# A change to a kernel

A Trainium2 kernel in raw Bass. Each change is traced through the code before it is run; then its result is given, and at the end why.

## The inputs

From the reference program:

~~~python
kernel_name = 'mk_cond_seq_d2_seqx_r4_622d43'
~~~

The reference program's inputs, by name, type and shape:

~~~text
x: float32 [8, 256, 512]
itok_B_17_1546: int32 [8]
itok_B_1_2: int32 [8]
_lenS: int32 [8]
L0_cond_Wq: float32 [512, 512]
L0_cond_Wk: float32 [512, 512]
L0_cond_Wv: float32 [512, 512]
L0_cond_Wp: float32 [512, 512]
L0_cond_bp: float32 [512]
L0_cond_cW1: float32 [512, 2048]
L0_cond_cb1: float32 [2048]
L0_cond_cW2: float32 [2048, 512]
L0_cond_cb2: float32 [512]
L0_cond_mW1: float32 [1024, 2048]
L0_cond_mb1: float32 [2048]
L0_cond_mW2: float32 [2048, 512]
L0_cond_mb2: float32 [512]
L1_cond_W_down: float32 [3, 512, 256]
L1_cond_b_down: float32 [3, 256]
L1_cond_W_up: float32 [3, 256, 512]
L1_cond_b_up: float32 [3, 512]
L1_cond_ln_w: float32 [3, 512]
L1_cond_ln_b: float32 [3, 512]
~~~

## The kernel

This version passes the check below. Parts that the changes do not touch are left out, as marked.

~~~python
from contextlib import ExitStack
import concourse.bass as bass
from concourse import mybir
F32 = mybir.dt.float32
F32R = mybir.dt.float32r
I32 = mybir.dt.int32
ACT = mybir.ActivationFunctionType
ALU = mybir.AluOpType
AX_X = mybir.AxisListType.X
P = 128
LN_EPS = 1e-5
KB = 1024
def build(nc, x, codes, experts, Wq, Wk, Wv, Wp, bp, cW1, cb1, cW2, cb2, mW1, mb1, mW2, mb2,
          W_down, b_down, W_up, b_up, ln_w, ln_b, out):
    B, T, V = x.shape
    H = cW1.shape[1]
    E, _, BN = W_down.shape
    SEQ = 2
    TB = SEQ * T
    NB = B // SEQ
    NBAT = NB // 2
# ... lines 22 to 26 left out
    NQ = H // (2 * P)
    QB = 3 * NQ
    RB = 2 * NQ
    EW = KT * BN
    x_rows = x.rearrange("b t v -> (b t) v")
    out_rows = out.rearrange("b t v -> (b t) v")
    cw1 = cW1.rearrange("(k p) n -> p k n", p=P)
    mw1 = mW1.rearrange("(k p) n -> p k n", p=P)
    cw2 = cW2.rearrange("(c p) n -> p c n", p=P)
    mw2 = mW2.rearrange("(c p) n -> p c n", p=P)
    square = [w.rearrange("(k p) n -> p k n", p=P) for w in (Wq, Wk, Wv, Wp)]
    down_v = W_down.rearrange("e (k p) n -> p (e k) n", p=P)
    up_v = W_up.rearrange("e (k p) n -> p (e k) n", p=P)
    bdown_v = b_down.rearrange("e (m p) -> (e m) p", p=P)
    row_of = lambda a: a.rearrange("(o b) -> o b", o=1)
    ln_v = (ln_w, ln_b)
    bup_v = b_up.rearrange("e (k p) -> (e k) p", p=P)
# ... lines 44 to 49 stand in the diff
    for _, n in BIAS:
        offs.append(at_row)
        at_row += n // P
    NROW = at_row
    BP, CB1, CB2, MB1, MB2 = offs
    with ExitStack() as ctx:
        sb = lambda name, shape, dt=F32: ctx.enter_context(nc.sbuf_tensor(name, shape, dt))
        sem = lambda name: ctx.enter_context(nc.semaphore(name))
        arena = sb("arena", [P, 220 * 256])
        base = nc.sbuf_base - 220 * KB
        at = lambda name, off, shape, dt=F32: nc.alloc_sbuf_tensor_at(name, shape, dt, offset=base + off)
        X0, Y0, W1H, W1R, W2R, SB0, ACC0, R0, S0 = (k * KB for k in (0, 56, 112, 144, 152, 160, 184, 200, 216))
        ident = sb("ident", [P, P])
        bias = sb("bias", [P, NROW])
# ... lines 64 to 79 left out
        stat = sb("stat", [P, TT, 6])
        mv = sb("mv", [P, TT, 2])
        veps = sb("veps", [P, TT])
        rstd = sb("rstd", [P, TT])
        mhalf = sb("mhalf", [P, TT])
        ssum = sb("ssum", [P, 2 * TT])
        nmean = sb("nmean", [P, 2 * TT])
        ssq = sb("ssq", [P, 2 * TT])
        warm = sb("warm", [P, 1])
        ta_hi = at("ta_hi", X0, [P, 7, 2, TB], F32R)
        ta_lo = at("ta_lo", X0 + 28 * KB, [P, 7, 2, TB], F32R)
        tc_hi = at("tc_hi", Y0, [P, 7, 2, TB], F32R)
        tc_lo = at("tc_lo", Y0 + 28 * KB, [P, 7, 2, TB], F32R)
        hid_hi = [at(f"hid_hi{i}", o, [P, 2, 2, 2, TB], F32R) for i, o in enumerate((Y0, X0))]
# ... lines 94 to 101 stand in the diff
        w2_raw = at("w2_raw", W2R, [P, 2, 2, V])
        sbc = at("sbc", SB0, [P, 3, 4, TB])
        acc = at("acc", ACC0, [P, KT, 2 * TB])
        xf = at("xf", R0, [P, 2, KT, TB])
        xs = at("xs", W1H + 16 * KB, [P, 2, KT, TB])
        x_hi = at("x_hi", X0, [P, 2, KT, TB], F32R)
        x_lo = at("x_lo", X0 + 16 * KB, [P, 2, KT, TB], F32R)
        y_hi = [at(f"y_hi{i}", o, [P, KT, TB], F32R) for i, o in enumerate((X0 + 32 * KB, Y0 + 32 * KB))]
        y_lo = [at(f"y_lo{i}", o, [P, KT, TB], F32R) for i, o in enumerate((X0 + 40 * KB, Y0 + 40 * KB))]
        probs = at("probs", X0 + 48 * KB, [P, 2, TT, T])
        aw_hi = [at(f"aw_hi{i}", Y0 + o * KB, [P, KT * V], F32R) for i, o in enumerate((0, 16))]
        aw_lo = [at(f"aw_lo{i}", Y0 + o * KB, [P, KT * V], F32R) for i, o in enumerate((8, 24))]
        pT_hi = [at(f"pT_hi{i}", o, [P, SEQ, TS * T], F32R) for i, o in enumerate((Y0 + 48 * KB, SB0))]
        pT_lo = [at(f"pT_lo{i}", o, [P, SEQ, TS * T], F32R) for i, o in enumerate((Y0 + 52 * KB, SB0 + 4 * KB))]
        vv_hi = [at(f"vv_hi{i}", o, [P, TT, V], F32R) for i, o in enumerate((W1H, SB0 + 8 * KB))]
        vv_lo = [at(f"vv_lo{i}", o, [P, TT, V], F32R) for i, o in enumerate((W1H + 8 * KB, SB0 + 16 * KB))]
        ao = at("ao", ACC0, [P, 2, KT, TB])
        x_raw = at("x_raw", W2R, [P, TT, V])
        sjunk = at("sjunk", X0 + 24 * KB, [P, 5, 2, V])
        t_f = at("t_f", W2R, [P, 2, 2, TB])
        wq_raw = at("wq_raw", W1R, [P, KT, V])
        wk_raw = at("wk_raw", Y0 + 32 * KB, [P, KT, V])
        wv_raw = at("wv_raw", ACC0, [P, KT, V])
        wp_raw = at("wp_raw", ACC0 + 8 * KB, [P, KT, V])
        wt_hi = [at(f"wt_hi{i}", X0 + 16 * i * KB, [P, KT, V], F32R) for i in range(3)]
        wt_lo = [at(f"wt_lo{i}", X0 + (16 * i + 8) * KB, [P, KT, V], F32R) for i in range(3)]
        wp_hi = at("wp_hi", SB0, [P, KT, V], F32R)
        wp_lo = at("wp_lo", SB0 + 8 * KB, [P, KT, V], F32R)
        bias_rows = at("bias_rows", SB0 + 16 * KB, [P, P])
        e_raw = [at(f"e_raw{k}", o, [P, 2, EW]) for k, o in enumerate((W1R, W2R, X0 + 48 * KB))]
        pair = lambda name, off, shape, size: (at(name + "h", off, shape, F32R), at(name + "l", off + size * KB, shape, F32R))
        e_at = {o: pair(f"e{k}", o, [P, SEQ, EW], 8) for k, o in enumerate((SB0, R0, Y0, Y0 + 16 * KB))}
        e_dn = [e_at[o] for o in (SB0, SB0, R0, SB0)]
        e_up = [e_at[o] for o in (R0, R0, Y0, Y0 + 16 * KB)]
        xp = [pair(f"xp{k}", o, [P, KT, TB], 8) for k, o in enumerate((W1H, Y0, Y0 + 32 * KB, W1H))]
        h3 = [pair(f"h3{k}", o, [P, MT, TB], 4) for k, o in enumerate((X0 + 48 * KB, X0 + 32 * KB, W1H + 16 * KB,
                                                                      SB0 + 16 * KB))]
        gel = [at(f"gel{k}", o, [P, MT, TB]) for k, o in enumerate((S0, X0 + 40 * KB, W1H + 24 * KB, S0))]
        ln_p = [at(f"ln_p{k}", o, [P, SEQ, 2, V]) for k, o in enumerate((W2R, Y0, Y0 + 48 * KB, X0))]
        def z_tile(pp, t):
            return acc[:, t, pp * TB:(pp + 1) * TB]
        ps = [ctx.enter_context(nc.psum_tensor(f"bank{i}", [P, 512], F32)) for i in range(8)]
# ... lines 144 to 150 stand in the diff
        w2_in = [sem(f"w2_in{s}") for s in range(2)]
        e_in = [[sem(f"e_in{t}_{s}") for s in range(2)] for t in range(3)]
        pre_in = [sem(f"pre_in{s}") for s in range(3)]
        pre_out = [sem(f"pre_out{s}") for s in range(3)]
        ln_in = [sem(f"ln_in{s}") for s in range(2)]
        stored = [sem(f"stored{s}") for s in range(2)]
        wtr_mm, fold_mm, bias_mm, v_mm, s_mm, pT_mm, down_mm, up_mm, l2_mm = (sem(n) for n in (
            "wtr_mm", "fold_mm", "bias_mm", "v_mm", "s_mm", "pT_mm", "down_mm", "up_mm",
            "l2_mm"))
        tr_mm, y_mm, pv_mm, x_h, ao_done = ([sem(f"{n}{k}") for k in range(KT)] for n in ("tr_mm", "y_mm", "pv_mm", "x_h", "ao_done"))
        z_done = [sem(f"z_done{p}") for p in range(2)]
        p1_mm, p2_mm, p3_mm, p4_mm, p5_mm, p6_mm, p7_mm = (sem(f"p{i}_mm") for i in range(1, 8))
        wtr_hi, wp_h, fold_hi, y_h, v_h, pT_h, exp_done, w1_h1, w1_h2, w2_h, e_h, xp_h, h3_h, t_hi = (
            sem(n) for n in ("wtr_hi", "wp_h", "fold_hi", "y_h", "v_h", "pT_h", "exp_done", "w1_h1",
                             "w1_h2", "w2_h", "e_h", "xp_h", "h3_h", "t_hi"))
        wtr_lo, wp_l, fold_lo, x_l, y_l, v_l, pT_l, w1_l1, w1_l2, w2_l, e_l, xp_l, h3_l, t_lo = (
            sem(n) for n in ("wtr_lo", "wp_l", "fold_lo", "x_l", "y_l", "v_l", "pT_l", "w1_l1", "w1_l2", "w2_l",
                             "e_l", "xp_l", "h3_l", "t_lo"))
        s1_done, s2_done, s5_done, c11_done, c12_done, c22_done, c21_done = (sem(n) for n in (
            "s1_done", "s2_done", "s5_done", "c11_done", "c12_done", "c22_done", "c21_done"))
        g_done = {k: sem(f"g{k}_done") for k in ("11", "12", "22", "21")}
        hid_h = {k: sem(f"hid_h{k}") for k in ("11", "12", "22", "21")}
        hid_l = {k: sem(f"hid_l{k}") for k in ("11", "12", "22", "21")}
        s_step, t_step, evac, resid_done, clip_done = (sem(n) for n in (
            "s_step", "t_step", "evac", "resid_done", "clip_done"))
        consts, iotas, ident_ready, bias_ready, ids_step, ids_ready, cb_step = (sem(n) for n in (
            "consts", "iotas", "ident_ready", "bias_ready", "ids_step", "ids_ready", "cb_step"))
        max_done, nmax_done, rinv_done, probs_done = (sem(n) for n in (
            "max_done", "nmax_done", "rinv_done", "probs_done"))
        sum_done, nmean_done, ssq_done = sem("sum_done"), sem("nmean_done"), sem("ssq_done")
        st_done, ag_done, ve_done, rstd_done, z_cent = (sem(n) for n in (
            "st_done", "ag_done", "ve_done", "rstd_done", "z_cent"))
# ... lines 183 to 188 stand in the diff
        T_NO = {n: k for k, n in enumerate(T_ORDER)}
        W_NO = {n: k for k, n in enumerate(("A11", "A12", "S1", "S2", "A22", "S3", "S4"))}
        BANKS = ((4, 5, 3), (0, 1, 2))
        TR_BANK, Y_BANK, S_BANK, V_BANK = (0, 0, 0, 4), (4, 4, 4, 0), (0, 0, 0, 4), (4, 4, 0, 4)
        E_STAGE = ((0, 0, 0, 0, 0, 0, 0, 0), (0, 0, 1, 1, 2, 2, 0, 0))
        E_LANDS = ((1, 1, 2, 2, 3, 3, 4, 4), (5, 5, 1, 1, 1, 1, 6, 6))
        E_RANK = ((0, 1, 2, 3, 4, 5, 6, 7), (0, 1, 4, 5, 2, 3, 6, 7))
        TILE = {"11": (0, 0, 0), "12": (0, 1, 1), "22": (1, 1, 2), "21": (1, 0, 3)}
        def mm3(dst, w_h, w_l, a_h, a_l, start, stop, **kw):
            nc.tensor.matmul(dst, w_l, a_h, start=start, stop=False, **kw)
            nc.tensor.matmul(dst, w_h, a_h, start=False, stop=False, **kw)
            return nc.tensor.matmul(dst, w_h, a_l, start=False, stop=stop, **kw)
        raws = ((wq_raw, wq_in), (wk_raw, wk_in), (wv_raw, wv_in))
# ... lines 202 to 206 left out
        def pe_prologue(pe):
# ... lines 208 to 210 left out
            def weight_tile(c):
# ... lines 212 to 216 left out
                for k in range(KT):
                    last = nc.tensor.transpose(ps[4 + c % 4][:, k * P:(k + 1) * P], src[:, k, d * P:(d + 1) * P],
                                               ident[:, :])
                last.then_inc(wtr_mm, 1)
            def fold_scores(d):
                pe.wait_ge(wtr_lo, 2 * d + 2)
                for m in range(KT):
                    last = mm3(ps[m][:, :], wt_hi[0][:, d, m * P:(m + 1) * P], wt_lo[0][:, d, m * P:(m + 1) * P],
                               wt_hi[1][:, d, :], wt_lo[1][:, d, :], d == 0, d == KT - 1)
                    if d == KT - 1:
                        last.then_inc(fold_mm, 1)
            def fold_values(m):
                for k in range(KT):
# ... lines 230 to 232 left out
                    last = mm3(ps[4 + m][:, :], wt_hi[2][:, k, m * P:(m + 1) * P], wt_lo[2][:, k, m * P:(m + 1) * P],
                               wp_hi[:, k, :], wp_lo[:, k, :], k == 0, k == KT - 1)
                last.then_inc(fold_mm, 1)
# ... lines 236 to 255 left out
        def pe_tr(pe, n, tiles=range(4)):
            pe.wait_ge(x_in, 16 * (n + 1))
            for k in (3, 0, 1, 2) if n == 2 else tiles:
# ... lines 259 to 267 left out
                for t in range(TT):
                    last = nc.tensor.transpose(ps[TR_BANK[n] + k][:, t * P:(t + 1) * P],
                                               x_raw[:, t, k * P:(k + 1) * P], ident[:, :])
                last.then_inc(tr_mm[k], 1)
        def pe_y(pe, n):
# ... lines 273 to 278 left out
            for k in range(KT):
# ... lines 280 to 282 left out
                for j in (2, 3, 0, 1) if n == 3 else range(KT):
# ... lines 284 to 292 left out
                    last = mm3(ps[Y_BANK[n] + j][:, :], aw_hi[0][:, w], aw_lo[0][:, w], x_hi[:, i, k, :],
                               x_lo[:, i, k, :], k == 0, k == KT - 1)
                    if k == KT - 1:
                        last.then_inc(y_mm[j], 1)
        def pe_scores(pe, n):
            i = n % 2
            pe.wait_ge(y_l, 4 * n + 4)
            for t in range(TT):
# ... lines 301 to 305 left out
                elif n == 2:
                    pe.wait_ge(y_l, 12 + (2, 3, 0, 1).index(t) + 1)
# ... lines 308 to 312 left out
                for k in range(KT):
                    last = mm3(ps[S_BANK[n] + t][:, 0:T], y_hi[i][:, k, t * P:(t + 1) * P],
                               y_lo[i][:, k, t * P:(t + 1) * P], x_hi[:, i, k, seq], x_lo[:, i, k, seq],
                               k == 0, k == KT - 1)
                last.then_inc(s_mm, 1)
        def pe_values(pe, n):
# ... lines 319 to 324 left out
            for t in range(TT):
# ... lines 326 to 334 left out
                for k in range(KT):
                    last = mm3(ps[V_BANK[n] + t][:, :], x_hi[:, i, k, t * P:(t + 1) * P],
                               x_lo[:, i, k, t * P:(t + 1) * P], aw_hi[1][:, k * V:(k + 1) * V],
                               aw_lo[1][:, k * V:(k + 1) * V], k == 0, k == KT - 1)
                last.then_inc(v_mm, 1)
        def pe_probs_T(pe, n):
            i = n % 2
            for b in range(SEQ):
# ... lines 343 to 347 left out
                for u in range(TS):
                    for s in range(TS):
                        last = nc.tensor.transpose(ps[2 * i + b][:, u * T + s * P:u * T + (s + 1) * P],
                                                   probs[:, i, b * TS + s, u * P:(u + 1) * P], ident[:, :])
                last.then_inc(pT_mm, 1)
        def pe_attend(pe, n):
            i = n % 2
            bank0 = 0 if i else 4
            for b in range(SEQ):
                pe.wait_ge(pT_l, 2 * n + b + 1)
                for e in range(KT):
# ... lines 359 to 362 left out
                    for u in range(TS):
                        w = b * TS + u
                        last = mm3(ps[bank0 + e][:, b * T:(b + 1) * T], vv_hi[i][:, w, e * P:(e + 1) * P],
                                   vv_lo[i][:, w, e * P:(e + 1) * P], pT_hi[i][:, b, u * T:(u + 1) * T],
                                   pT_lo[i][:, b, u * T:(u + 1) * T], u == 0, u == TS - 1)
                    if b == SEQ - 1:
                        last.then_inc(pv_mm[e], 1)
# ... lines 370 to 391 left out
        def pe_down(pe, n, parts=(0, 1)):
# ... lines 393 to 395 left out
            for m in parts:
# ... lines 397 to 404 left out
                for s in range(SEQ):
                    pe.wait_ge(e_l, 8 * bb + E_RANK[bb][4 * pp + s] + 1)
                    for k in range(KT):
# ... lines 408 to 410 left out
                        last = mm3(ps[b0 + m][:, s * T:(s + 1) * T], d_hi[:, s, w], d_lo[:, s, w],
                                   p_hi[:, k, s * T:(s + 1) * T], p_lo[:, k, s * T:(s + 1) * T],
                                   k == 0, k == KT - 1)
                last.then_inc(down_mm, 1)
        def pe_up(pe, n):
# ... lines 416 to 436 left out
            for t in range(TT):
                s, tok = t // TS, slice(t * P, (t + 1) * P)
                pe.wait_ge(e_l, 8 * bb + E_RANK[bb][4 * pp + 2 + s] + 1)
                for m in range(MT):
                    w = slice(m * V, (m + 1) * V)
                    last = mm3(ps[b0 + t][:, :], t_hi3[:, m, tok], t_lo3[:, m, tok], u_hi[:, s, w],
                               u_lo[:, s, w], False, True, skip_group_check=True)
                last.then_inc(up_mm, 1)
        def pe_mlp(pe, b):
            def l1(i, bank, w, t, start):
                hi, lo = (tc_hi, tc_lo) if phase_of(i) == 2 else (ta_hi, ta_lo)
                which = phase_of(i) // 2
                if i in (0, 1, 2 * NQ, 2 * NQ + 1):
                    pe.wait_ge(t_lo, 14 * b + 7 * which + T_NO[t] + 1)
                for k in range(2):
                    last = mm3(ps[BANKS[i % 2][bank]][:, :], w1_hi[i % 2][:, W_NO[w], k, :],
                               w1_lo[i % 2][:, W_NO[w], k, :], hi[:, T_NO[t], k, :], lo[:, T_NO[t], k, :],
# ... lines 454 to 462 stand in the diff
                        pe.wait_ge(ao_done[0], 2 * b + 1 + i)
                    l1(i, 0, "A11", "B11", True).then_inc(p1_mm, 1)
                elif which == 2:
                    if i >= 2:
                        pe.wait_ge(c11_done, g - 1)
                    else:
# ... lines 469 to 475 stand in the diff
                        pe.wait_ge(ao_done[3 - i], 2 * b + 2)
                    l1(i, 2, "S1", "T1", True).then_inc(p5_mm, 1)
                else:
                    pe.wait_ge(s1_done, g + 1)
                    l1(i, 0, "S2", "T2", False).then_inc(p6_mm, 1)
# ... lines 481 to 487 stand in the diff
                    pe.wait_ge(c22_done, g + 1)
# ... lines 489 to 495 stand in the diff
                r = l2_of(b, i)
                reg, slot = phase_of(i) // 2, r % 2
                t, j = divmod(k, KT)
                if k == 0:
                    pe.wait_ge(w2_l, r + 1)
                    pe.wait_ge(hid_l["11"], r + 1)
                    pe.wait_ge(hid_l["21"], r + 1)
                elif k == KT:
                    pe.wait_ge(hid_l["12"], r + 1)
                    pe.wait_ge(hid_l["22"], r + 1)
                if 8 * (r - RB * b) + k >= 2:
                    pe.wait_ge(evac, 8 * r + k - 1)
                else:
                    pe.wait_ge(ao_done[2 + k], 2 * b + 1)
                for c in range(2):
                    w = slice(j * P, (j + 1) * P)
                    last = mm3(ps[6 + k % 2][:, :], w2_hi[reg][:, slot, c, w], w2_lo[reg][:, slot, c, w],
                               hid_hi[reg][:, slot, c, t, :], hid_lo[reg][:, slot, c, t, :], c == 0, c == 1)
                last.then_inc(l2_mm, 1)
# ... lines 515 to 517 left out
            for it in range(2, QB + 2):
                new, old, dn = it < QB, 2 <= it - 1 < QB, has_l2(it - 2)
                for step, which in enumerate((1, 2, 7, 5, 6, 4, 3)):
# ... lines 521 to 529 left out
                if dn:
                    l2(it - 2, 7)
        def pe_program(pe):
            pe_prologue(pe)
            for b in range(NBAT):
                pe_attention(pe, b)
                pe_mlp(pe, b)
            pe_down(pe, 2 * NBAT - 2)
            pe_down(pe, 2 * NBAT - 1)
            pe_up(pe, 2 * NBAT - 2)
            pe_up(pe, 2 * NBAT - 1)
        def act_copy(dst, src):
            return nc.scalar.activation(dst, src, ACT.Copy)
        def raw_blocks(i):
# ... lines 544 to 554 stand in the diff
                    for e in range(KT):
                        act.wait_ge(pv_mm[e], 2 * b + 1)
                elif b:
                    act.wait_ge(p3_mm, QB * b)
                    act.wait_ge(xd_out, 32 * b)
# ... lines 560 to 573 stand in the diff
            act.wait_ge(w2_in[r % 2], 16 * (r // 2) + 16)
            if r % RB >= 2:
                act.wait_ge(l2_mm, 8 * (r - 1))
            if i >= NQ:
                act.wait_ge(p3_mm, quad(b, 2 * NQ))
            act_copy(w2_hi[phase_of(i) // 2][:, r % 2, :, :], w2_raw[:, r % 2, :, :]).then_inc(w2_h, 1)
        def act_slot_free(act, b, i, key):
            j = i - 3
            if j < 0:
                return
            if phase_of(j) == 1:
                act.wait_ge(pre_out[j % 3], 16 * pre_count(b, j))
            else:
                act.wait_ge(hid_l[key], l2_of(b, j) + 1)
        def act_s(act, b, i, which):
            g = quad(b, i)
            landed, bank, tile, key, done = {1: (p1_mm, 0, 0, "11", s1_done), 2: (p6_mm, 0, 1, "12", s2_done),
# ... lines 591 to 605 left out
        def act_c21_copy(act, b, i):
            act_slot_free(act, b, i, "21")
            act.wait_ge(p4_mm, quad(b, i) + 1)
            act_copy(sbc[:, i % 3, 3, :], ps[BANKS[i % 2][0]][:, :]).then_inc(c21_done, 1)
        def act_gelu(act, b, i, key):
            g, r = quad(b, i), l2_of(b, i)
# ... lines 612 to 615 left out
            if key == "21" and phase_of(i) == 0:
                act_slot_free(act, b, i, key)
                act.wait_ge(p4_mm, g + 1)
                last = nc.scalar.activation(dst, ps[BANKS[i % 2][0]][:, :], ACT.Gelu, **kw)
                last.then_inc(c21_done, 1)
                act.wait_ge(c21_done, g + 1)
                return
            act.wait_ge({"11": c11_done, "12": c12_done, "22": c22_done, "21": c21_done}[key], g + 1)
            nc.scalar.activation(dst, dst, ACT.Gelu, **kw).then_inc(g_done[key], 1)
        def act_hid(act, b, i, key):
            r = l2_of(b, i)
            c, t, tile = TILE[key]
            reg = phase_of(i) // 2
            if key != "21" or reg:
                act.wait_ge(g_done[key], gelu_count(b, i, key))
            if r % NQ >= 2:
                act.wait_ge(l2_mm, 8 * (r - 2) + 4 + 4 * t)
            elif reg:
                act.wait_ge(p3_mm, quad(b, 2 * NQ))
# ... lines 635 to 641 stand in the diff
            1 for q in range(NQ, i + 1) if q % 3 == i % 3)
        def t_source(which, name):
            if which == 0:
                return ao[:, int(name[2]) - 1, 2 * (int(name[1]) - 1):2 * int(name[1]), :]
            tok = int(name[2]) - 1
            return acc[:, 2 * (int(name[1]) - 1):2 * int(name[1]), tok * TB:(tok + 1) * TB]
        T_SLOT = {"T1": 0, "T2": 1, "T3": 0, "T4": 1}
        T_STEP = {"T1": 1, "T2": 2, "T3": 3, "T4": 4}
        def t_value(which, name):
            return t_source(which, name) if name[0] == "B" else t_f[:, T_SLOT[name], :, :]
        def act_t(act, b, which, name):
            hi = tc_hi if which else ta_hi
            if name[0] == "T":
                act.wait_ge(t_step, 8 * b + 4 * which + T_STEP[name])
            elif which:
                act.wait_ge(evac, 8 * (RB * b + NQ))
# ... lines 658 to 670 left out
        def act_x_copy(act, n):
            for c, k in enumerate((3, 0, 1, 2) if n == 2 else range(KT)):
# ... lines 673 to 701 left out
        def act_expert_piece(act, bb, k):
            pp, part, s = k // 4, k // 2 % 2, k % 2
            n = 2 * bb + pp
            act.wait_ge(e_in[E_STAGE[bb][k]][s], 16 * E_LANDS[bb][k])
            if n == 0:
                if part:
# ... lines 708 to 711 left out
            elif n == 1:
                if part:
# ... lines 714 to 716 left out
            elif n == 2:
                if part:
                    act.wait_ge(p3_mm, QB * NBAT)
                else:
                    act.wait_ge(resid_done, 2 * NBAT)
            elif part:
                act.wait_ge(p3_mm, QB * NBAT)
# ... lines 724 to 726 left out
            dst = (e_up if part else e_dn)[n][0]
            act_copy(dst[:, s, :], e_raw[E_STAGE[bb][k]][:, s, :]).then_inc(e_h, 1)
        def act_xp(act, n):
            bb, pp = divmod(n, 2)
            for j in range(KT):
                act.wait_ge(clip_done, 4 * n + j + 1)
                if j == 0:
# ... lines 734 to 736 left out
                    else:
                        act.wait_ge(p3_mm, QB * (bb + 1))
                act_copy(xp[n][0][:, j, :], acc[:, j, pp * TB:(pp + 1) * TB]).then_inc(xp_h, 1)
        def act_up_bias(act, n):
            bb, pp = divmod(n, 2)
            for j in range(KT):
                act.wait_ge(xp_l, 4 * n + j + 1)
                for s in range(SEQ):
                    c0 = (2 * n + s) * KT + j
                    part = acc[:, j, pp * TB + s * T:pp * TB + (s + 1) * T]
                    last = nc.scalar.activation(part, part, ACT.Identity, bias=bu_all[:, c0:c0 + 1])
                last.then_inc(xb_done, 1)
        def act_down(act, n, parts=(0, 1)):
            bb, pp = divmod(n, 2)
            bank0 = (0, 4, 0, 2)[n]
            for m in parts:
                act.wait_ge(down_mm, 2 * n + m + 1)
                if m == 0:
                    if n == 0:
                        act.wait_ge(w1_l2, 2 * QB)
                    elif n == 1:
                        act.wait_ge(s_mm, 12)
                    elif n == 2:
                        act.wait_ge(p3_mm, QB * NBAT)
# ... lines 761 to 763 left out
                for s in range(SEQ):
# ... lines 765 to 768 left out
                    last = nc.scalar.activation(gel[n][:, m, cols], bank[:, cols], ACT.Gelu,
                                                bias=bd_all[:, c0:c0 + 1])
                last.then_inc(h3_h, 1)
        def act_mlp(act, b, tail):
            cms_t = {10: ("B11", "B21"), 11: ("T1", "B22"), 12: ("T2",), 13: ("T3",), 14: ("T4",)}
            for it in range(QB + 2):
# ... lines 775 to 779 left out
                flat, border = NQ + 2 <= it < 2 * NQ + 2, it == 2 * NQ + 1
# ... lines 781 to 792 left out
                if it in (2, 2 * NQ + 2):
# ... lines 794 to 798 left out
                if 0 < it < QB - 1 and not flat and it not in (2, 2 * NQ + 2):
# ... lines 800 to 836 left out
        def act_prologue(act):
            act.dma_start(exp_i[:, :], row_of(experts)).then_inc(experts_in, 16)
            for c, (i, d) in enumerate(T_SEQ):
# ... lines 840 to 847 left out
            for slot, bank0, tiles in ((0, 0, range(KT)), (1, 4, range(KT - 1))):
                act_tiles(act, fold_mm, slot * KT, bank0,
                          lambda k: aw_hi[slot][:, k * V:(k + 1) * V], fold_hi, tiles)
        def act_attention(act, b):
# ... lines 852 to 854 left out
            if b == 0:
                act_x_hi(act, n)
                act_tiles(act, fold_mm, KT, 4, lambda k: aw_hi[1][:, k * V:(k + 1) * V], fold_hi, (KT - 1,))
# ... lines 858 to 930 left out
        A_NO = {pt: c for c, pt in enumerate(A_STAT)}
        def act_stats(act):
            for c, (pp, t) in enumerate(A_STAT):
# ... lines 934 to 942 left out
        def act_program(act):
            act_prologue(act)
            for b in range(NBAT):
                act_attention(act, b)
                act_mlp(act, b, b + 1 < NBAT)
            act_expert_last(act)
        sub = lambda dst, a, hi: nc.vector.tensor_tensor(dst, a, hi.bitcast(F32), ALU.subtract)
        def dve_y(dve, n):
            for c, j in enumerate((2, 3, 0, 1) if n == 3 else range(KT)):
                dve.wait_ge(y_h, 4 * n + c + 1)
                sub(y_lo[n % 2][:, j, :], ps[Y_BANK[n] + j][:, :], y_hi[n % 2][:, j, :]).then_inc(y_l, 1)
        def dve_tiles(dve, hi_sem, n0, bank0, hi, lo, lo_sem, tiles=range(4)):
            for k in tiles:
# ... lines 956 to 968 stand in the diff
            nc.vector.tensor_tensor(sf[:, 1, :, :], sf[:, 0, :, :], a11, ALU.subtract).then_inc(s_step, 1)
# ... lines 970 to 976 stand in the diff
                if p < 2:
                    sub(w1_lo[i % 2][:, p, :, :], (a11, a12)[p], w1_hi[i % 2][:, p, :, :]).then_inc(w1_l1, 1)
                else:
# ... lines 980 to 986 stand in the diff
            sub(w1_lo[i % 2][:, 5:7, :, :], (s_g if i == 1 else s_f)[:, 2:4, :, :], w1_hi[i % 2][:, 5:7, :, :]).then_inc(w1_l2, 1)
        def dve_w2(dve, b, i):
            r = l2_of(b, i)
            reg = phase_of(i) // 2
            dve.wait_ge(w2_h, r + 1)
            sub(w2_lo[reg][:, r % 2, :, :], w2_raw[:, r % 2, :, :], w2_hi[reg][:, r % 2, :, :]).then_inc(w2_l, 1)
        def dve_s_pre(dve, b, i, which):
            g = quad(b, i)
            landed, bank, tile, done = {1: (p1_mm, 0, 0, s1_done), 2: (p6_mm, 0, 1, s2_done),
                                        5: (p5_mm, 2, 2, s5_done)}[which]
            if i < 2 * NQ + 3:
                dve.wait_ge({1: c11_done, 2: c12_done, 5: c22_done}[which], g - 2)
            else:
# ... lines 1000 to 1003 left out
        in_count = lambda b, i: sum(1 for q in range(2 * NQ + 3, QB) if q % 3 == i % 3) * b + sum(
            1 for q in range(2 * NQ + 3, i + 1) if q % 3 == i % 3)
        def dve_c21_pre(dve, b, i):
            dve.wait_ge(p4_mm, quad(b, i) + 1)
            if i < 2 * NQ + 3:
                dve.wait_ge(c21_done, quad(b, i) - 2)
            dst = sbc[:, i % 3, 3, :]
            nc.vector.tensor_tensor(dst, ps[BANKS[i % 2][0]][:, :], dst, ALU.add).then_inc(c21_done, 1)
        def dve_c(dve, b, i, key):
            g = quad(b, i)
            first, landed, bank, tile, done = {"11": (s1_done, p2_mm, 1, 0, c11_done),
                                               "22": (s5_done, p7_mm, 0, 2, c22_done),
                                               "12": (s2_done, p3_mm, 2, 1, c12_done)}[key]
# ... lines 1017 to 1027 left out
        def dve_evac(dve, b, i, k):
# ... lines 1029 to 1036 left out
            if r % RB == NQ and k == 0:
# ... lines 1038 to 1043 left out
        def dve_t_sum(dve, b, which, name):
# ... lines 1045 to 1047 left out
            if name == "T1":
                if which:
                    dve.wait_ge(evac, 8 * (RB * b + NQ))
                    dve.wait_ge(w2_l, RB * b + NQ)
# ... lines 1052 to 1072 left out
        def dve_resid(dve, b, t):
            if t == 0:
                dve.wait_ge(t_hi, 14 * b + 14)
                dve.wait_ge(t_lo, 14 * b + 14)
                if b:
                    dve.wait_ge(xr_in, 32 * b)
# ... lines 1079 to 1117 left out
        def dve_expert_piece(dve, bb, k):
            pp, part, s = k // 4, k // 2 % 2, k % 2
            hi, lo = (e_up if part else e_dn)[2 * bb + pp]
# ... lines 1121 to 1160 left out
        R_NO = {pt: 4 * NBAT - 3 + c + 1 for c, pt in enumerate(R_TILE)}
# ... lines 1162 to 1206 left out
        def dve_prologue(dve):
# ... lines 1208 to 1216 left out
            for c, (i, d) in enumerate(T_SEQ):
# ... lines 1218 to 1223 left out
            for slot, bank0, tiles in ((0, 0, range(KT)), (1, 4, (0, 1))):
                dve_tiles(dve, fold_hi, slot * KT, bank0, lambda k: aw_hi[slot][:, cols(k)],
                          lambda k: aw_lo[slot][:, cols(k)], fold_lo, tiles)
# ... lines 1227 to 1230 left out
            dve_tiles(dve, fold_hi, KT, 4, lambda k: aw_hi[1][:, cols(k)], lambda k: aw_lo[1][:, cols(k)], fold_lo, (2,))
# ... lines 1232 to 1243 left out
        def dve_attention(dve, b):
# ... lines 1245 to 1247 left out
            if b == 0:
                dve_x_lo(dve, n)
                dve_tiles(dve, fold_hi, KT, 4, lambda k: aw_hi[1][:, k * V:(k + 1) * V],
                          lambda k: aw_lo[1][:, k * V:(k + 1) * V], fold_lo, (KT - 1,))
# ... lines 1252 to 1307 left out
        def dve_mlp_flat(dve, b, it):
            third = it >= 2 * NQ
            if it == 2 * NQ + 1:
# ... lines 1311 to 1326 left out
            if it == NQ + 2:
                dve_evac(dve, b, NQ - 1, 7)
# ... lines 1329 to 1374 left out
        def dve_mlp(dve, b):
            for it in range(QB + 2):
# ... lines 1377 to 1379 left out
                if NQ + 2 <= it < 2 * NQ + 2:
# ... lines 1381 to 1389 left out
                first_down = it == 2 * NQ + 2
# ... lines 1391 to 1481 left out
        def pool_program(pool):
            nc.gpsimd.memset(ident[:, :], 0.0).then_inc(iotas, 1)
            nc.gpsimd.iota(feat_i[:, :], pattern=[[P, KT]], base=0, channel_multiplier=1).then_inc(iotas, 1)
            pool.wait_ge(iotas, 2)
            nc.gpsimd.affine_select(out=ident[:, :], in_=ident[:, :], compare_op=ALU.not_equal, fill=1.0, base=0,
                                    pattern=[[-1, P]], channel_multiplier=1).then_inc(ident_ready, 1)
            pool.wait_ge(consts, 1)
            halves = [slice(2 * h, 2 * h + 2) for h in range(2)]
            singles = [slice(t, t + 1) for t in range(TT)]
            for n in range(NB):
                last = (halves[0], singles[2], singles[3]) if n == NB - 2 else tuple(singles[t] for t in (0, 1, 3, 2))
                for c, part in enumerate(halves if n < NB - 2 else last):
                    pool.wait_ge(ve_done, (2 * n if n < NB - 1 else 2 * NB - 1) + c + 1)
# ... lines 1495 to 1502 stand in the diff
        def load_w2(sp, b, i):
            r = l2_of(b, i)
            src = mw2 if phase_of(i) else cw2
            c = 2 * chunk_of(i)
            sp.dma_start(w2_raw[:, r % 2, :, :], src[:, c:c + 2, :]).then_inc(w2_in[r % 2], 16)
        def load_x(sp, n):
            sp.dma_start(x_raw[:, :, :], x_rows[n * TB:(n + 1) * TB, :].rearrange("(t p) v -> p t v", p=P))\
                .then_inc(x_in, 16)
        def load_piece(sp, bb, k):
            pp, part, s = k // 4, k // 2 % 2, k % 2
            stage = E_STAGE[bb][k]
            e = expert_id(sp, 4 * bb + 2 * pp + s)
            if part:
                sp.dma_start(e_raw[stage][:, s, :].rearrange("p (k n) -> p k n", k=MT),
                             up_v[:, bass.ds(e * MT, MT), :]).then_inc(e_in[stage][s], 16)
            else:
                sp.dma_start(e_raw[stage][:, s, :].rearrange("p (k n) -> p k n", k=KT),
                             down_v[:, bass.ds(e * KT, KT), :]).then_inc(e_in[stage][s], 16)
        def load_norm(sp, n):
            bb, pp = divmod(n, 2)
            for s in range(SEQ):
                e = expert_id(sp, 4 * bb + 2 * pp + s)
                for i, src in enumerate(ln_v):
                    sp.dma_start(ln_p[n][:, s, i, :], src[bass.ds(e, 1), :].to_broadcast([P, V])).then_inc(ln_in[pp], 16)
        def store_pair(sp, n):
            bb, pp = divmod(n, 2)
            for t in range(TT):
                sp.wait_ge(z_done[pp], 4 * bb + t + 1)
# ... lines 1531 to 1539 stand in the diff
                        sp.wait_ge(t_lo, 14 * b + 7 * (it // NQ // 2) + 6 + it % 2)
                    if r >= 2:
                        sp.wait_ge(w2_l, r - 1)
                    load_w2(sp, b, it)
                if it == QB - 2 and b + 1 == NBAT:
# ... lines 1545 to 1551 stand in the diff
                    sp.wait_ge(up_mm, 8 * b)
                    sp.wait_ge(xd_out, 32 * b)
                    for t in range(2):
                        sp.dma_start(xf[:, t, :, :].rearrange("p k n -> p (k n)"), xt_d[t, :, :]).then_inc(xr_in, 16)
                j = it - 1
                if NQ <= j < 2 * NQ - 3:
                    g = quad(b, j)
                    sp.wait_ge(c12_done, g + 1)
                    sp.wait_ge(c21_done, g + 1)
                    sp.dma_start(pre_d[j - NQ, :, :], sbc[:, j % 3, :, :].rearrange("p c n -> p (c n)"))\
                        .then_inc(pre_out[j % 3], 16)
                j = it + 1
                if 2 * NQ + 3 <= j < QB:
                    for key in ("11", "12", "22", "21"):
                        sp.wait_ge(hid_l[key], l2_of(b, j - 3) + 1)
                    src = NQ + chunk_of(j)
# ... lines 1568 to 1570 left out
        def sync_program(sp):
            for i, d in T_SEQ:
                load_weight_tile(sp, i, d)
            sp.dma_start(wp_raw[:, :, :], square[3]).then_inc(wp_in, 16)
            sp.wait_ge(ids_ready, 1)
            for b in range(B):
                e = expert_id(sp, b)
                sp.dma_start(bias_rows[BD + b * MT:BD + (b + 1) * MT, :], bdown_v[bass.ds(e * MT, MT), :]).then_inc(bd_in, 16)
                sp.dma_start(bias_rows[BU + b * KT:BU + (b + 1) * KT, :], bup_v[bass.ds(e * KT, KT), :]).then_inc(bu_in, 16)
            load_x(sp, 0)
            sp.dma_start(codes_i[:, :], row_of(codes).to_broadcast([P, B])).then_inc(codes_in, 16)
            sp.wait_ge(wtr_mm, 2 * KT)
            load_w1(sp, 0, 0)
            load_w1(sp, 0, 1)
            for k in range(KT):
                sp.wait_ge(tr_mm[k], 1)
# ... lines 1587 to 1594 stand in the diff
                load_x(sp, 2 * b)
                sp.wait_ge(w1_l2, 2 * QB * b)
# ... lines 1597 to 1603 stand in the diff
                    sp.dma_start(aw_hi[0][:, cols].bitcast(F32), proj_hi[:, 0, cols]).then_inc(aw_in[2 * h], 16)
                    sp.dma_start(aw_lo[0][:, cols].bitcast(F32), proj_lo[:, 0, cols]).then_inc(aw_in[2 * h], 16)
                for k in range(KT):
                    sp.wait_ge(tr_mm[k], 2 * b + 1)
                load_x(sp, 2 * b + 1)
                sp.dma_start(aw_hi[1][:, :].bitcast(F32), proj_hi[:, 1, :]).then_inc(aw_in[1], 16)
                sp.dma_start(aw_lo[1][:, :].bitcast(F32), proj_lo[:, 1, :]).then_inc(aw_in[1], 16)
                sp.wait_ge(xf_done, 8 * b + 4)
                sp.dma_start(xt_d[0, :, :], xs[:, 0, :, :].rearrange("p k n -> p (k n)")).then_inc(xd_out, 16)
                for k in (2, 3):
                    sp.wait_ge(e_l, 8 * (b - 1) + k - 1)
                    load_piece(sp, b - 1, k)
                for k in range(KT):
                    sp.wait_ge(tr_mm[k], 2 * b + 2)
                load_norm(sp, 2 * b - 2)
                sp.wait_ge(xf_done, 8 * b + 8)
                sp.dma_start(xt_d[1, :, :], xs[:, 1, :, :].rearrange("p k n -> p (k n)")).then_inc(xd_out, 16)
# ... lines 1621 to 1636 left out
            sp.wait_ge(p3_mm, QB * NBAT)
# ... lines 1638 to 1667 left out
def kernel(**inputs):
# ... lines 1669 to 1673 left out
    for name in _INS:
        a = np.ascontiguousarray(inputs[name])
        arrays[f"in_{name}"] = a
        args.append(nc.dram_tensor(f"in_{name}", a.shape, mybir.dt.from_np(a.dtype), kind="ExternalInput").ap())
    shape = inputs['x'].shape
    args.append(nc.dram_tensor("out_0", shape, F32, kind="ExternalOutput").ap())
# ... lines 1680 to 1682 left out
~~~

## The check

Each version is built for the chip and then run in the instruction-level simulator with its race detector on. The run must end, and the outputs must be finite and agree with the reference within bounds. A version can fail by a data race, a semaphore race, a deadlock, NaN or inf, wrong values, a read of memory that it has not written, or a refusal by the build. The simulator fills memory that was never written with NaN and refuses most reads of bytes that still belong to an earlier tile.

## Change 1, to the kernel above

~~~diff
--- before.py
+++ after.py
@@ -44,6 +44,8 @@
     proj_hi = nc.dram_tensor("proj_hi", (P, 2, KT * V), F32, kind="Internal").ap()
     proj_lo = nc.dram_tensor("proj_lo", (P, 2, KT * V), F32, kind="Internal").ap()
     pre_d = nc.dram_tensor("pre_d", (NQ - 3, P, 4 * TB), F32, kind="Internal").ap()
+    KEPT = tuple(range(2, NQ)) + tuple(range(2 * NQ, QB))
+    w1_d = nc.dram_tensor("w1_d", (len(KEPT), P, 2, 7, 2, P), F32, kind="Internal").ap()
     xt_d = nc.dram_tensor("xt_d", (2, P, KT * TB), F32, kind="Internal").ap()
     BIAS = ((bp, V), (cb1, H), (cb2, V), (mb1, H), (mb2, V))
     offs, at_row = [], 0
@@ -94,8 +96,9 @@
         hid_lo = [at(f"hid_lo{i}", o + 16 * KB, [P, 2, 2, 2, TB], F32R) for i, o in enumerate((Y0, X0))]
         w2_hi = [at(f"w2_hi{i}", o + 32 * KB, [P, 2, 2, V], F32R) for i, o in enumerate((Y0, X0))]
         w2_lo = [at(f"w2_lo{i}", o + 40 * KB, [P, 2, 2, V], F32R) for i, o in enumerate((Y0, X0))]
-        w1_hi = [at(f"w1_hi{i}", W1H + o * KB, [P, 7, 2, P], F32R) for i, o in enumerate((18, 0))]
-        w1_lo = [at(f"w1_lo{i}", W1H + (o + 7) * KB, [P, 7, 2, P], F32R) for i, o in enumerate((18, 0))]
+        w1_both = [at(f"w1_both{i}", W1H + o * KB, [P, 2, 7, 2, P], F32R) for i, o in enumerate((18, 0))]
+        w1_hi = [t[:, 0, :, :, :] for t in w1_both]
+        w1_lo = [t[:, 1, :, :, :] for t in w1_both]
         s_f = at("s_f", S0, [P, 4, 2, P])
         s_g = at("s_g", X0 + 52 * KB, [P, 4, 2, P])
         w1_raw = at("w1_raw", W1R, [P, 2, KT, 2 * P])
@@ -144,7 +147,7 @@
         wq_in, wk_in, wv_in = ([sem(f"w{w}_in{t}") for t in range(KT)] for w in "qkv")
         wp_in, bias_in, codes_in, experts_in, bd_in = (sem(n) for n in (
             "wp_in", "bias_in", "codes_in", "experts_in", "bd_in"))
-        proj_out, x_in, xd_out, xr_in = sem("proj_out"), sem("x_in"), sem("xd_out"), sem("xr_in")
+        split_out, x_in, xd_out, xr_in = sem("split_out"), sem("x_in"), sem("xd_out"), sem("xr_in")
         aw_in = [sem(f"aw_in{s}") for s in range(3)]
         bu_in, xf_done, xb_done = sem("bu_in"), sem("xf_done"), sem("xb_done")
         w1_in = [sem(f"w1_in{s}") for s in range(2)]
@@ -183,6 +186,11 @@
         phase_of = lambda i: i // NQ
         chunk_of = lambda i: (i + NQ - 3) % NQ if i >= 2 * NQ else i % NQ
         quad = lambda b, i: QB * b + i
+        is_kept = lambda b, i: b > 0 and i in KEPT
+        split_no = lambda b, i: quad(b, i) - (sum(1 for j in KEPT if j < i) if b else 0)
+        kept_same = lambda b, i: sum(1 for j in KEPT if j < i and j % 2 == i % 2) if b else 0
+        w1_landed = lambda b, i, part=1: 16 * (QB // 2 * b + i // 2 + kept_same(b, i) + part)
+        w1_stored = lambda i: 64 + 16 * sum(1 for j in KEPT if j <= i)
         has_l2 = lambda i: 0 <= i < QB and phase_of(i) != 1
         l2_of = lambda b, i: RB * b + (i if i < NQ else i - NQ)
         T_ORDER = ("B11", "B21", "T1", "B22", "T2", "T3", "T4")
@@ -454,9 +462,12 @@
                                start and k == 0, k == 1, skip_group_check=True)
                 return last
             def first(i, which):
-                g = quad(b, i)
+                g, n = quad(b, i), split_no(b, i)
                 if which == 1:
-                    pe.wait_ge(w1_l1, 3 * g + 2)
+                    if is_kept(b, i):
+                        pe.wait_ge(w1_in[i % 2], w1_landed(b, i, 1))
+                    else:
+                        pe.wait_ge(w1_l1, 3 * n + 2)
                     if i >= 2:
                         pe.wait_ge(c21_done, g - 1)
                     else:
@@ -469,7 +480,8 @@
                         pe.wait_ge(ao_done[1], 2 * b + 1 + i)
                     l1(i, 1, "A12", "B21", True).then_inc(p2_mm, 1)
                 elif which == 5:
-                    pe.wait_ge(w1_l1, 3 * g + 3)
+                    if not is_kept(b, i):
+                        pe.wait_ge(w1_l1, 3 * n + 3)
                     if i >= 2:
                         pe.wait_ge(c12_done, g - 1)
                     else:
@@ -481,7 +493,10 @@
             def second(i, which):
                 g = quad(b, i)
                 if which == 7:
-                    pe.wait_ge(w1_l2, 2 * g + 2)
+                    if is_kept(b, i):
+                        pe.wait_ge(w1_in[i % 2], w1_landed(b, i, 2))
+                    else:
+                        pe.wait_ge(w1_l2, 2 * split_no(b, i) + 2)
                     pe.wait_ge(s2_done, g + 1)
                     l1(i, 0, "S3", "T3", False).then_inc(p7_mm, 1)
                 elif which == 4:
@@ -489,7 +504,7 @@
                     l1(i, 0, "A22", "T4", False).then_inc(p4_mm, 1)
                 else:
                     if i < 2:
-                        pe.wait_ge(w1_l2, 2 * g + 2)
+                        pe.wait_ge(w1_l2, 2 * split_no(b, i) + 2)
                     pe.wait_ge(s5_done, g + 1)
                     l1(i, 2, "S4", "B22", False).then_inc(p3_mm, 1)
             def l2(i, k):
@@ -544,11 +559,15 @@
             raw = w1_raw[:, i % 2, :, :]
             return raw[:, 0:2, 0:P], raw[:, 2:4, 0:P], raw[:, 0:2, P:2 * P], raw[:, 2:4, P:2 * P]
         def act_w1_first(act, b, i, part):
-            g = quad(b, i)
+            if is_kept(b, i):
+                return
+            g, n = quad(b, i), split_no(b, i)
             sf = s_g if i == 1 else s_f
             a11, a12, _, _ = raw_blocks(i)
             if part == 0:
-                act.wait_ge(w1_in[i % 2], 16 * (g // 2) + 16)
+                act.wait_ge(w1_in[i % 2], w1_landed(b, i))
+                if b == 0 and i - 2 in KEPT:
+                    act.wait_ge(split_out, w1_stored(i - 2))
                 if i >= 2:
                     act.wait_ge(p6_mm, g - 1)
                 elif i:
@@ -560,14 +579,16 @@
                 act_copy(w1_hi[i % 2][:, 0, :, :], a11).then_inc(w1_h1, 1)
                 act_copy(w1_hi[i % 2][:, 1, :, :], a12).then_inc(w1_h1, 1)
             else:
-                act.wait_ge(s_step, 4 * g + 3)
+                act.wait_ge(s_step, 4 * n + 3)
                 act_copy(w1_hi[i % 2][:, 2:4, :, :], sf[:, 0:2, :, :]).then_inc(w1_h1, 1)
         def act_w1_second(act, b, i):
-            g = quad(b, i)
+            if is_kept(b, i):
+                return
+            g, n = quad(b, i), split_no(b, i)
             if i >= 2:
                 act.wait_ge(p3_mm, g - 1)
             act_copy(w1_hi[i % 2][:, 4, :, :], raw_blocks(i)[3]).then_inc(w1_h2, 1)
-            act.wait_ge(s_step, 4 * g + 4)
+            act.wait_ge(s_step, 4 * n + 4)
             act_copy(w1_hi[i % 2][:, 5:7, :, :], (s_g if i == 1 else s_f)[:, 2:4, :, :]).then_inc(w1_h2, 1)
         def act_w2(act, b, i):
             r = l2_of(b, i)
@@ -635,7 +656,7 @@
             elif b:
                 act.wait_ge(z_done[1], 4 * b)
             else:
-                act.wait_ge(proj_out, 64)
+                act.wait_ge(split_out, 64)
             act_copy(hid_hi[reg][:, r % 2, c, t, :], sbc[:, i % 3, tile, :]).then_inc(hid_h[key], 1)
         gelu_count = lambda b, i, key: l2_of(b, i) + 1 if key != "21" else NQ * b + (i - 2 * NQ) + 1
         pre_count = lambda b, i: sum(1 for q in range(NQ, 2 * NQ - 3) if q % 3 == i % 3) * b + sum(
@@ -956,13 +977,15 @@
                 dve.wait_ge(hi_sem, n0 + k + 1)
                 sub(lo(k), ps[bank0 + k][:, :], hi(k)).then_inc(lo_sem, 1)
         def dve_s(dve, b, i):
-            g = quad(b, i)
+            if is_kept(b, i):
+                return
+            g = split_no(b, i)
             a11, a12, a21, a22 = raw_blocks(i)
             sf = s_g if i == 1 else s_f
             if g and i != 1:
                 dve.wait_ge(w1_l1, 3 * g)
                 dve.wait_ge(w1_l2, 2 * g)
-            dve.wait_ge(w1_in[i % 2], 16 * (g // 2) + 16)
+            dve.wait_ge(w1_in[i % 2], w1_landed(b, i))
             nc.vector.tensor_tensor(sf[:, 0, :, :], a21, a22, ALU.add).then_inc(s_step, 1)
             nc.vector.tensor_tensor(sf[:, 2, :, :], a11, a21, ALU.subtract).then_inc(s_step, 1)
             dve.wait_ge(s_step, 4 * g + 1)
@@ -970,7 +993,9 @@
             dve.wait_ge(s_step, 4 * g + 3)
             nc.vector.tensor_tensor(sf[:, 3, :, :], a12, sf[:, 1, :, :], ALU.subtract).then_inc(s_step, 1)
         def dve_w1_first(dve, b, i, parts=(0, 1, 2)):
-            g = quad(b, i)
+            if is_kept(b, i):
+                return
+            g = split_no(b, i)
             a11, a12, _, _ = raw_blocks(i)
             for p in parts:
                 dve.wait_ge(w1_h1, 3 * g + p + 1)
@@ -980,7 +1005,9 @@
                     sub(w1_lo[i % 2][:, 2:4, :, :], (s_g if i == 1 else s_f)[:, 0:2, :, :],
                         w1_hi[i % 2][:, 2:4, :, :]).then_inc(w1_l1, 1)
         def dve_w1_second(dve, b, i):
-            g = quad(b, i)
+            if is_kept(b, i):
+                return
+            g = split_no(b, i)
             dve.wait_ge(w1_h2, 2 * g + 1)
             sub(w1_lo[i % 2][:, 4, :, :], raw_blocks(i)[3], w1_hi[i % 2][:, 4, :, :]).then_inc(w1_l2, 1)
             dve.wait_ge(w1_h2, 2 * g + 2)
@@ -1495,8 +1522,22 @@
                     nc.gpsimd.tensor_tensor(rstd[:, part], veps[:, part], mhalf[:, part], ALU.pow).then_inc(rstd_done, 1)
         def expert_id(sp, seq):
             return sp.value_load(exp_id[0:1, seq:seq + 1], min_val=0, max_val=E - 1)
+        def kept_part(t, part):
+            return (t[:, :, 0:4, :, :] if part == 1 else t[:, :, 4:7, :, :]).rearrange("p h w k n -> p h (w k n)")
+        def load_kept(sp, b, i, part):
+            sp.wait_ge(w1_in[i % 2], w1_landed(b, i, part) - 16)
+            if i >= 2:
+                sp.wait_ge(p6_mm if part == 1 else p3_mm, quad(b, i - 2) + 1)
+                if part == 2 and i < 4:
+                    sp.wait_ge(p4_mm, quad(b, i - 2) + 1)
+            sp.dma_start(kept_part(w1_both[i % 2][:, :, :, :, :], part).bitcast(F32),
+                         kept_part(w1_d[KEPT.index(i), :, :, :, :, :], part))\
+                .then_inc(w1_in[i % 2], 16)
+        def store_kept(sp, i):
+            sp.wait_ge(split_out, w1_stored(i) - 16)
+            sp.dma_start(w1_d[KEPT.index(i), :, :, :, :, :].rearrange("p h w k n -> p (h w k n)"),
+                         w1_both[i % 2][:, :, :, :, :].rearrange("p h w k n -> p (h w k n)").bitcast(F32)).then_inc(split_out, 16)
         def load_w1(sp, b, i):
-            g = quad(b, i)
             src = (cw1[:, 0:KT, :], mw1[:, 0:KT, :], mw1[:, KT:2 * KT, :])[phase_of(i)]
             c = chunk_of(i) * 2 * P
             sp.dma_start(w1_raw[:, i % 2, :, :], src[:, :, c:c + 2 * P]).then_inc(w1_in[i % 2], 16)
@@ -1531,9 +1572,19 @@
                 sp.dma_start(out_rows[n * TB + t * P:n * TB + (t + 1) * P, :], z_tile(pp, t)).then_inc(stored[pp], 16)
         def sync_mlp(sp, b):
             for it in range(QB + 2):
-                if it + 2 < QB:
-                    sp.wait_ge(w1_l2, 2 * quad(b, it) + 2)
+                if it + 2 < QB and not is_kept(b, it + 2):
+                    last = max(j for j in range(it + 1) if j % 2 == it % 2 and not is_kept(b, j))
+                    sp.wait_ge(w1_l2, 2 * split_no(b, last) + 2)
+                    if is_kept(b, it):
+                        sp.wait_ge(w1_in[it % 2], w1_landed(b, it, 2))
                     load_w1(sp, b, it + 2)
+                if b == 0 and it in KEPT:
+                    sp.wait_ge(w1_l2, 2 * it + 2)
+                    store_kept(sp, it)
+                if it + 2 < QB and is_kept(b, it + 2):
+                    load_kept(sp, b, it + 2, 1)
+                if 1 <= it < QB - 1 and is_kept(b, it + 1):
+                    load_kept(sp, b, it + 1, 2)
                 if has_l2(it):
                     r = l2_of(b, it)
                     if it in (0, 1, 2 * NQ, 2 * NQ + 1):
@@ -1545,7 +1596,7 @@
                     load_piece(sp, b, 4)
                     load_piece(sp, b, 5)
                 if it == QB and b + 1 == NBAT:
-                    sp.wait_ge(w1_l2, 2 * QB * NBAT)
+                    sp.wait_ge(w1_l2, 2 * split_no(NBAT - 1, QB))
                     load_piece(sp, b, 0)
                     load_piece(sp, b, 1)
                 if b and it == 4:
@@ -1587,8 +1638,8 @@
             load_x(sp, 1)
             sp.wait_ge(fold_lo, 2 * KT)
             for slot in range(2):
-                sp.dma_start(proj_hi[:, slot, :], aw_hi[slot][:, :].bitcast(F32)).then_inc(proj_out, 16)
-                sp.dma_start(proj_lo[:, slot, :], aw_lo[slot][:, :].bitcast(F32)).then_inc(proj_out, 16)
+                sp.dma_start(proj_hi[:, slot, :], aw_hi[slot][:, :].bitcast(F32)).then_inc(split_out, 16)
+                sp.dma_start(proj_lo[:, slot, :], aw_lo[slot][:, :].bitcast(F32)).then_inc(split_out, 16)
             sync_mlp(sp, 0)
             for b in range(1, NBAT):
                 sp.wait_ge(w2_l, RB * b)
@@ -1597,7 +1648,7 @@
                 load_piece(sp, b - 1, 0)
                 load_piece(sp, b - 1, 1)
                 sp.wait_ge(p3_mm, QB * b)
-                sp.wait_ge(proj_out, 64)
+                sp.wait_ge(split_out, 64)
                 half = KT * V // 2
                 for h in range(2):
                     cols = slice(h * half, (h + 1) * half)
~~~

### Trace

1. The hunks, in order.
- `KEPT` and DRAM `w1_d` are added.
- `w1_both` replaces separate `w1_hi`/`w1_lo` tensors, which become slices of it.
- `proj_out` is renamed `split_out`.
- Helpers `is_kept`, `split_no`, `kept_same`, `w1_landed`, `w1_stored` are added.
- PE `first`/`second`: kept quads wait on `w1_in` instead of `w1_l1`/`w1_l2`.
- ACT `act_w1_first`/`act_w1_second`: return for kept quads, use new counts, and wait on `split_out` in batch 0.
- `act_hid`: wait renamed.
- DVE `dve_s`, `dve_w1_first`, `dve_w1_second`: return for kept quads, use new counts.
- SP: `kept_part`, `load_kept`, `store_kept` are added, and `sync_mlp` issues them.
- The late `w1_l2` wait before expert pieces is recounted.
- The projection stores and the batch-1 wait use `split_out`, still at 64.

2. Layout. `w1_both` is [P, 2, 7, 2, 128] fp32, or 14336 bytes, which is 14 KiB. At W1H = 112 KiB, index 1 covers 112 to 126 and index 0 covers 130 to 144. The low half starts 7 KiB in, as `(o + 7) * KB` did. No byte moves. `kept_part` flattens `w k n`, contiguous inside one `h`, and keeps partitions in dim 0. Both sides have shape [P, 2, 1024] or [P, 2, 768]. The F32 bitcast of an F32R destination is dtype-preserving in size. These operands close.

3. Counts. Take NQ = 8 as an example, so QB = 24 and KEPT = 2..7, 16..23. In batch 1 the split quads are 0, 1, 8..15. `split_no(1,0)` = 24, `split_no(1,1)` = 25, `split_no(1,8)` = 32 - 6 = 26, `split_no(1,15)` = 33, and `split_no(1,24)` = 48 - 14 = 34. That is 24 + 10 splits. `w1_h1`, `w1_l1` step by 3, `w1_l2`, `w1_h2` by 2, and `s_step` by 4, and all the printed waits use this number. The recounted `2 * split_no(NBAT - 1, QB)` = 68 is exactly reached. The printed `w1_l2, 2 * QB` wait in `act_down` concerns batch 0 and is reached too. No printed wait exceeds its final count.

4. Can `w1_in` be met by the wrong increments? On parity 0, batch 0 leaves 12*16 = 192. Quad 0 of batch 1 makes 208. Quad 2 part 1 waits `w1_landed(1,2,1) - 16` = 208 and makes 224; part 2 waits 224 and makes 240. Quad 4 part 1 waits `16*(12+2+1+1) - 16` = 240. Quad 8 is loaded at it = 6, after `w1_landed(1,6,2)` = 16*(12+3+2+2) = 304, and lands at `w1_landed(1,8)` = 16*(12+4+3+1) = 320. Each DMA is issued only after its predecessor's full 16, so an intermediate value cannot mix two transfers. The last part 2, quad 23, goes out at it = 22 < QB - 1. This closes.

5. Does a kept load overwrite weights still being read? Part 1 replaces A11, A12, S1, S2 after `p6_mm` of quad i-2; the PE issues 1, 2, 5, 6 in that order. The Trainium skill's TensorE page says matmuls complete in program order. Part 2 replaces A22, S3, S4 after `p3_mm`, the last of 7, 4, 3 in the steady loop. For quads 0 and 1 the prologue order is left out, but `p4_mm` is also waited. Product 4 waits for `c22_done`, which follows product 7. All readers are covered.

6. Raw slots. At it = 6 in batch 1, `last` is 0, and `w1_l2` for split 24 is waited before quad 8 fills `w1_raw[0]`. Quads 2, 4, 6 do not read the raw slot. At it = 8, `last` = 8. This closes.

7. The stores in batch 0. At it = 2, SP waits `w1_l2 >= 6`, so DVE has finished the last low part; its earlier low parts precede on the strict FIFO queue, and the high parts precede through `w1_h1`/`w1_h2`. `store_kept(2)` waits `split_out >= 64` and raises it to 80. `act_w1_first(0, 4, 0)` waits 80 before rewriting `w1_both[0]`. Quad 8 waits for store 6, quad 9 for store 7. Could this cycle? The store sits right after `load_w1(it + 2)`, under the same `w1_l2` value, and ACT already needed that load. No cycle appears in the printed lines.

8. Who waits for the final stores? `w1_stored(22)` = 64 + 13*16 = 272 and `w1_stored(23)` = 288. `store_kept(23)` waits 272, so store 22 is covered for SP and for what follows its later loads. The name `split_out` is new, so every use stands in the diff. Those uses are 64 in `act_hid`, `w1_stored(i - 2)` in ACT with i at most 23 (quad 21, value 256), `w1_stored(i) - 16` in `store_kept` (at most 272), and 64 in `sync_program`. No wait asks for 288. Can an ACT wait in batch 1 supply it? No: the condition is `if b == 0 and i - 2 in KEPT`.

9. What touches the same bytes afterwards? `store_kept(23)` reads `w1_both[1]`, 112 to 126 KiB. In batch 1, attention index n = 2 uses `vv_hi[0]` at 112 to 120 and `vv_lo[0]` at 120 to 128. Later the split of quad 1 writes `w1_hi[1]` with no wait on the store. The chain into batch 1 contains `p3_mm >= QB * b`, PE progress that says nothing about the store, and `split_out >= 64`, true since the start of batch 0.

10. The DRAM side: `load_kept(sp, 1, 23, 1)` at it = 21 reads `w1_d[13]`, written by store 23. Its waits are `w1_in` and `p6_mm`; neither carries store 23's completion. Could sharing SP's queue order them? The Trainium skill's DMA page says two DMAs through one queue are not ordered, and that a dependent DMA needs a wait on the first one's completion semaphore. For quad 22 the 272 wait inside `store_kept(23)` supplies that wait; for quad 23 nothing does. In real time the gap is long, so values would probably be right, but no wait orders the pair.

11. Remaining places. PE's part-2 wait before product 7 also covers 4 and 3 for kept quads, since 7 comes first in the loop. `dve_s` skips kept quads and protects `s_f` with both `w1_l1` and `w1_l2`. Both close.

12. Weighing: addresses, counts and progress hold. The open fault is the last batch-0 store, quad QB - 1. Its SBUF source is reused in batch 1 and its DRAM destination is read back, while the highest wait on `split_out` is one store short. The missing edge exists on every schedule, so the race detector should report two unordered accesses, first on the reuse of the W1H region or else on `w1_d`. The doubt is whether the detector credits queue order between SP's DMAs.

Verdict before the run: it fails with a data race (chance of passing: 14 in 100).

### Result

The version passed the check. It also gave the right result on a Trainium2 chip.

## Why change 1 passed

A near version failed with a data race:

~~~text
RaceCondition: Single-core race (core 0)
WRITE(w1_both0_61) without proper synchronization with prior op READ(w1_both0_61) which is PE instruction #3030, but this WRITE is only synchronized with PE instructions through #3023. The current op is SDMA packets on HWDGE queue of SP (qSPDynamicHW) engines 0,1,2,3,4,5,6,7,8,9,10,11,12,13,14,15 (#139 on engine 0).
Prior Instruction I-9957 :  PE Matmult wait:S[t_lo]>=20 out=[dt.float32@bank4_set:[[512, 128], [1, 512]]] in=[dt.float32r@ta_hi_49_set+5120:[[7168, 128], [1, 512]], dt.float32r@w1_both0_61_set+3072:[[3584, 128], [1, 128]]] start_tensor_calc=False stop_tensor_calc=False tile_size=(128, 128) tile_position=(0, 0) 
[cut]
~~~

From that version to this one:

~~~diff
--- before.py
+++ after.py
@@ -1529,4 +1529,6 @@
             if i >= 2:
                 sp.wait_ge(p6_mm if part == 1 else p3_mm, quad(b, i - 2) + 1)
+                if part == 2 and i < 4:
+                    sp.wait_ge(p4_mm, quad(b, i - 2) + 1)
             sp.dma_start(kept_part(w1_both[i % 2][:, :, :, :, :], part).bitcast(F32),
                          kept_part(w1_d[KEPT.index(i), :, :, :, :, :], part))\
~~~

The tightest place is the part-2 reload for quads 2 and 3. It overwrites A22, S3 and S4 of quad 0 or 1. `p3_mm` alone does not prove that product 7, which reads S3, is over. In product 3's branch, `if i < 2:` adds a `w1_l2` wait, which hints that in the unprinted prologue product 3 comes before product 7.

The near version lacks only `sp.wait_ge(p4_mm, quad(b, i - 2) + 1)`. Its message fits this. PE #3030 reads `w1_both0_61_set+3072` (in elements 1792 + 1280, the low half of slot 5, S3) and `ta_hi_49_set+5120` (slot 5, T3), into bank 4, after `t_lo` 20 = 14 + 5 + 1. That is product 7 of quad 0 in batch 1. The SP write was synchronized only through #3023. `p4_mm` closes it: product 4 waits for `c22_done`, whose producer waits for `p7_mm`.

The last store needs no wait of its own. The DMA skill page says a semaphore increment lands only after every earlier write of that SDMA engine. A later DMA on SP's queue with 128 partitions on both sides uses all 16 engines, so its full count also covers `store_kept(23)` (NQ = 8 as an example). The deciding rule comes from that page. That the detector credits it is likely, inferred from the pass.

The trace in hindsight. Steps 9 and 10 went wrong, and step 12 built on them: "for quad 23 nothing does". It was assumed that only a wait on `split_out` can prove the last store finished. The rule cited, that DMAs on one queue are unordered, concerns a dependent DMA issued with no completion wait between.

Here there is one. `load_kept` starts with `sp.wait_ge(w1_in[i % 2], w1_landed(b, i, part) - 16)`. For quad 23 part 1 that is quad 21's part 2, issued after the store, 128 partitions on both sides, so all 16 engines. This covers the read-back of `w1_d`.

For the SBUF reuse, `load_x(sp, 2 * b)` is issued after `sync_mlp(sp, 0)`, and `pe_tr` waits for `x_in`. The values that become `vv_hi` and `vv_lo` follow from it, so step 9's chain omitted the link that matters. The 128-partition shapes and these waits were printed.

Step 5 did close the near version's risk correctly through `p4_mm` and `c22_done`.

To carry over. When a DMA's own semaphore is never waited to its last count, check whether a later DMA on the same queue that uses all of the same SDMA engines is waited to its full 16 before the reuse. When one counter guards a buffer with several readers, check it against the reading order of the first trips too.
